# A change to a kernel

A Trainium2 kernel in raw Bass. Each change is traced through the code before it is run; then its result is given, and at the end why.

## The inputs

From the reference program:

~~~python
kernel_name = 'mk_xattn_ffn_d1_seqx_r2_95a615'
~~~

The reference program's inputs, by name, type and shape:

~~~text
x: float32 [1, 4096, 512]
ctx_1024: float32 [1, 3202, 512]
L0_xattn_Wq: float32 [512, 512]
L0_xattn_bq: float32 [512]
L0_xattn_Wk: float32 [512, 512]
L0_xattn_bk: float32 [512]
L0_xattn_Wv: float32 [512, 512]
L0_xattn_bv: float32 [512]
L0_xattn_Wo: float32 [512, 512]
L0_xattn_bo: float32 [512]
L0_ffn_W_enc: float32 [512, 1024]
L0_ffn_b_enc: float32 [1024]
L0_ffn_W_s2c: float32 [1024, 64]
L0_ffn_b_s2c: float32 [64]
L0_ffn_Wr: float32 [64, 8]
L0_ffn_br: float32 [8]
L0_ffn_W1: float32 [8, 64, 512]
L0_ffn_b1: float32 [8, 512]
L0_ffn_W2: float32 [8, 512, 64]
L0_ffn_b2: float32 [8, 64]
L0_ffn_W_c2s: float32 [64, 1024]
L0_ffn_b_c2s: float32 [1024]
L0_ffn_W_dec: float32 [1024, 512]
L0_ffn_b_dec: float32 [512]
L0_ffn_ln_g: float32 [512]
L0_ffn_ln_b: float32 [512]
~~~

## The kernel

This version passes the check below. Parts that the changes do not touch are left out, as marked.

~~~python
from contextlib import ExitStack
import concourse.bass as bass
from concourse import mybir
F32 = mybir.dt.float32
F32R = mybir.dt.float32r
BF16 = mybir.dt.bfloat16
ALU = mybir.AluOpType
ACT = mybir.ActivationFunctionType
AX_X = mybir.AxisListType.X
P = 128
BLK = 512
NQ = 4096
NK = 3202
NK_PAD = 3584
D = 512
DC = D // P
H = 16
HD = 32
HG = P // HD
# ... lines 20 to 22 left out
QB = NQ // BLK
KB = NK_PAD // BLK
KT = -(-NK // P)
# ... lines 26 to 28 left out
FC = FH // P
M = 64
E = 8
EH = 512
EC = EH // P
def as_f32(ap):
    return ap.bitcast(F32)
# ... lines 36 to 38 left out
def hold(eng, sem, n, passed):
    if not isinstance(n, int) or n > 0:
        eng.wait_ge(sem, n)
        eng.sem_inc(passed, 1)
class Tools:
    def __init__(self, nc, ctx):
        self.nc, self.ctx = nc, ctx
    def sb(self, name, shape, dt=F32):
        return self.ctx.enter_context(self.nc.sbuf_tensor(name, shape, dt))
    def banks(self, n, name):
# ... lines 49 to 55 stand in the diff
        w_in = t.sb("kv_w_in", [P, 2, DC, D])
        wk_hi, wk_lo = t.sb("wk_hi", [P, DC, D], F32R), t.sb("wk_lo", [P, DC, D], F32R)
        wv_hi, wv_lo = t.sb("wv_hi", [P, DC, D], F32R), t.sb("wv_lo", [P, DC, D], F32R)
        bk_col = t.sb("bk_col", [P, DC])
        bv_all = t.sb("bv_all", [P, D])
        c_in = t.sb("c_in", [P, 2, DC, BLK])
        c_hi, c_lo = t.sb("c_hi", [P, 2, DC, BLK], F32R), t.sb("c_lo", [P, 2, DC, BLK], F32R)
        k_hi, k_lo = t.sb("k_hi", [P, 2, DC, BLK], F32R), t.sb("k_lo", [P, 2, DC, BLK], F32R)
        v_out = t.sb("v_out", [P, 2, DC, D])
        bank = t.banks(4, "kv_bank")
        passed = t.sem("kv_bias_loaded_sp_passed")
        bias_loaded = t.sem("kv_bias_loaded")
        w_loaded = [t.sem("wk_loaded"), t.sem("wv_loaded")]
        w_hi_ready, w_lo_ready = t.sem("kv_w_hi_ready"), t.sem("kv_w_lo_ready")
        c_loaded = [t.sem("c_loaded0"), t.sem("c_loaded1")]
        c_hi_ready, c_lo_ready = t.sem("c_hi_ready"), t.sem("c_lo_ready")
# ... lines 72 to 82 stand in the diff
            with eng.Fori(1, PAIRS) as i:
                for u in range(2):
                    body(2 * i + u, u, i, True)
            body(2 * PAIRS, 0, PAIRS, False)
        with nc.Block() as block:
            @block.sync
            def _(sp):
                sp.dma_start(w_in[:, 0], wkT.rearrange("(c p) n -> p c n", p=P)).then_inc(w_loaded[0], 16)
                sp.dma_start(c_in[:, 0], ctxT[:, 0:BLK].rearrange("(c p) n -> p c n", p=P)).then_inc(c_loaded[0], 16)
                sp.dma_start(w_in[:, 1], wvT.rearrange("(c p) n -> p c n", p=P)).then_inc(w_loaded[1], 16)
                def load_next(b, u, before, more):
                    if more:
# ... lines 95 to 116 stand in the diff
                    act.wait_ge(w_loaded[w], 16)
                    act.activation(hi[:, :, :], w_in[:, w], ACT.Copy).then_inc(w_hi_ready, 1)
                    if w == 0:
                        act.wait_ge(c_loaded[0], 16)
                        for c in range(DC):
                            act.activation(c_hi[:, 0, c], c_in[:, 0, c], ACT.Copy).then_inc(c_hi_ready, 1)
                def body(b, u, before, more):
                    for n in range(DC):
                        act.wait_ge(job_done, JOBS * b + n + 1)
# ... lines 126 to 132 stand in the diff
                            act.activation(c_hi[:, 1 - u, c], c_in[:, 1 - u, c], ACT.Copy).then_inc(c_hi_ready, 1)
                blocks(act, body)
            @block.vector
            def _(dve):
                dve.sem_inc(bank_free, 4)
                for w, (hi, lo) in enumerate(((wk_hi, wk_lo), (wv_hi, wv_lo))):
                    dve.wait_ge(w_hi_ready, w + 1)
                    dve.tensor_tensor(lo[:, :, :], w_in[:, w], as_f32(hi[:, :, :]), ALU.subtract).then_inc(w_lo_ready, 1)
                    if w == 0:
                        for c in range(DC):
                            dve.wait_ge(c_hi_ready, c + 1)
                            dve.tensor_tensor(c_lo[:, 0, c], c_in[:, 0, c], as_f32(c_hi[:, 0, c]), ALU.subtract).then_inc(c_lo_ready, 1)
                def body(b, u, before, more):
# ... lines 146 to 154 stand in the diff
                        dve.tensor_tensor(v_out[:, u, n], bank[n][:, :], bv_all[:, :], ALU.add).then_inc(bank_free, 1)
                        for c in range(2 * n, 2 * n + 2) if more and n < DC // 2 else ():
                            dve.wait_ge(c_hi_ready, DC * (b + 1) + c + 1)
                            dve.tensor_tensor(c_lo[:, 1 - u, c], c_in[:, 1 - u, c], as_f32(c_hi[:, 1 - u, c]),
                                              ALU.subtract).then_inc(c_lo_ready, 1)
                blocks(dve, body)
            @block.tensor
            def _(pe):
# ... lines 163 to 169 stand in the diff
                        first = True
# ... lines 171 to 195 stand in the diff
        var_eps = t.sb("q_var_eps", [P, 2, 4])
        rstd = t.sb("q_rstd", [P, 2, 4])
        xT_hi, xT_lo = t.sb("xT_hi", [P, 2, DC, BLK], F32R), t.sb("xT_lo", [P, 2, DC, BLK], F32R)
        q_hi, q_lo = t.sb("q_hi", [P, 2, DC, BLK], F32R), t.sb("q_lo", [P, 2, DC, BLK], F32R)
# ... lines 200 to 206 stand in the diff
        passed_dve = t.sem("q_dve_passed")
        rstd_ready, xn_ready = t.sem("q_rstd_ready"), t.sem("xn_ready")
# ... lines 209 to 215 stand in the diff
            def pair(i):
                for u in range(2):
                    process(2 * i + u, u, i, lambda: prepare(2 * i + u + 1, 1 - u, i + u))
            pair(0)
            with eng.Fori(1, PAIRS) as i:
                pair(i)
            process(2 * PAIRS, 0, PAIRS, lambda: prepare(2 * PAIRS + 1, 1, PAIRS))
            process(2 * PAIRS + 1, 1, PAIRS, None)
# ... lines 224 to 237 stand in the diff
                pool.dma_start(bq_col[:, :], bq).then_inc(bias_loaded, 16)
                def prepare(b, u, before):
                    pool.wait_ge(mv_ready, 4 * (b + 1))
                    pool.tensor_tensor(var_eps[:, u], mean_var[:, u, :, 1], eps[:, :], ALU.add).then_inc(eps_ready, 1)
                    pool.wait_ge(eps_ready, b + 1)
                    pool.tensor_tensor(rstd[:, u], var_eps[:, u], neg_half[:, 0:4], ALU.pow).then_inc(rstd_ready, 1)
                def process(b, u, before, prepare_next):
                    if prepare_next:
                        prepare_next()
                    cols = bass.ds(b * BLK, BLK)
                    pool.wait_ge(q_lo_ready, 4 + DC * (b + 1))
# ... lines 249 to 260 stand in the diff
                        act.activation(xT_hi[:, u, c], tbank[c][:, :], ACT.Copy).then_inc(xT_hi_ready, 1)
                def process(b, u, before, prepare_next):
                    for n in range(DC):
# ... lines 264 to 266 left out
                        if n == 0:
                            act.wait_ge(bias_loaded, 16)
                            reach(act, q_stored[u], 32 * before)
                        act.activation(q_hi[:, u, n], bank[n][:, :], ACT.Identity, bias=bq_col[:, n:n + 1]).then_inc(q_hi_ready, 1)
                blocks(act, prepare, process)
            @block.vector
# ... lines 273 to 286 stand in the diff
                        dve.wait_ge(xT_hi_ready, DC * b + c + 1)
                        dve.tensor_tensor(xT_lo[:, u, c], tbank[c][:, :], as_f32(xT_hi[:, u, c]), ALU.subtract).then_inc(xT_lo_ready, 1)
                def q_low(b, u, n):
                    dve.wait_ge(q_hi_ready, DC * b + n + 1)
                    dve.scalar_tensor_tensor(q_lo[:, u, n], bank[n][:, :], bq_col[:, n:n + 1], as_f32(q_hi[:, u, n]),
# ... lines 292 to 298 stand in the diff
                    dve.wait_ge(w_hi_ready, 1)
                    dve.tensor_tensor(wq_lo[:, :, :], w_in[:, :, :], as_f32(wq_hi[:, :, :]), ALU.subtract).then_inc(w_lo_ready, 1)
# ... lines 301 to 307 stand in the diff
                        normalise(b + 1, 1 - u)
                    q_low(b, u, 1)
# ... lines 310 to 313 left out
                blocks(dve, first, process)
            @block.tensor
            def _(pe):
                def prepare(b, u, before):
                    pe.wait_ge(xn_ready, 4 * (b + 1))
                    reach(pe, xT_lo_ready, DC * b)
                    for c in range(DC):
                        for k in range(4):
                            mm = pe.transpose(tbank[c][:, k * P:(k + 1) * P], xn[:, u, k, c * P:(c + 1) * P], ident[:, :])
                        mm.then_inc(xT_done, 1)
                def process(b, u, before, prepare_next):
                    for n in range(DC):
# ... lines 326 to 331 left out
                        for c in range(DC):
                            cols = slice(n * P, (n + 1) * P)
                            for k, (w, xx) in enumerate(((wq_hi, xT_hi), (wq_hi, xT_lo), (wq_lo, xT_hi))):
                                mm = pe.matmul(bank[n][:, :], w[:, c, cols], xx[:, u, c],
                                               start=(c == 0 and k == 0), stop=(c == DC - 1 and k == 2))
                        mm.then_inc(job_done, 1)
                blocks(pe, prepare, process)
R_HI, R_MID, R_LO, R_MAX = 0, HD, 2 * HD, 3 * HD
R_END = R_MAX + 2 * HG
SLOTS = 6
QBUFS = 4
K_RING = 8
CHAINS = 2
S_RING, M_BANKS = 3, 4
# ... lines 346 to 350 left out
ST = len(STEPS)
FIRST_STEP = [STEPS.index((j, 0)) for j in range(QB)] + [ST]
# ... lines 353 to 358 left out
def key_slot(g, c):
    return (KB * g + c) % K_RING * BLK
# ... lines 361 to 403 left out
    t, at = 0, []
    for S, (g, s, j, kt) in enumerate(ALL_STEPS):
# ... lines 406 to 424 left out
def wanted():
    at = work_axis()
# ... lines 427 to 439 left out
    when, now = [], 0
# ... lines 441 to 443 left out
    return at, [job for job, _, _ in jobs], lead, when
def schedule():
    at, jobs, lead, when = wanted()
# ... lines 447 to 473 left out
    for S, (_, _, j, kt) in enumerate(ALL_STEPS):
        places.append([])
        for k, item in enumerate(ORDER[S % 2]):
            first = len(ring)
# ... lines 478 to 486 left out
            while left and (len(ring) - first < 2 or S >= left[0][2]):
                early = left[0][1] - at[S][k]
# ... lines 489 to 492 left out
            places[-1].append(range(first, len(ring)))
    assert not left
# ... lines 495 to 506 stand in the diff
        part_sum, moved_sum = t.sb("part_sum", [P, 2, HG, BLK]), t.sb("moved_sum", [P, CHAINS, HG, BLK])
        row_max = t.sb("row_max", [P, 2, 4, HG, KB])
        max_terms = t.sb("max_terms", [P, 4, HG, 2])
        neg_parts = t.sb("neg_parts", [P, 4, R_END], BF16)
        o_sb = t.sb("o_sb", [P, 2, BLK])
        den, rden_col = t.sb("den", [P, BLK]), t.sb("rden_col", [P, BLK // HD])
        s_bank = t.banks(S_RING, "s_bank")
        m_bank = t.banks(M_BANKS, "m_bank")
        [o_bank] = t.banks(1, "o_bank")
# ... lines 516 to 523 stand in the diff
        max_rows = [t.sem(f"max_rows{i}") for i in range(QBUFS)]
        s_done = t.sem("s_done")
        exp_done = t.sem("exp_done")
# ... lines 527 to 531 left out
        TILES = HG * ST
# ... lines 533 to 536 left out
        with nc.Block() as block:
            @block.sync
            def _(sp):
                def load_q(g, j):
                    for row, src in ((R_HI, qT_hi), (R_MID, qT_lo), (R_LO, qT_hi)):
                        sp.dma_start(as_f32(q_sb[j % QBUFS][row:row + HD, :, :]),
# ... lines 543 to 569 stand in the diff
                    if BANK_JOBS[p][0] == "rows":
                        spread_rows(*BANK_JOBS[p][1:])
                for S, (g, s, j, kt) in enumerate(ALL_STEPS):
                    if kt == 0 and S:
                        hold(sp, s_done, HG * S, passed)
                        if j == 0:
                            load_q(g, QBUFS - 1)
                            if g < NG - 1:
                                load_k(g + 1, 0)
# ... lines 579 to 584 stand in the diff
                    if j == QB - 1 and kt in range(4, KT, 4) and g < NG - 1:
                        hold(sp, s_done, HG * S, passed)
                        load_k(g + 1, kt // 4)
                        hold(sp, p_used, S, passed)
                        load_v(g + 1, kt // 4 - 1)
                    for places in PLACES[S]:
                        for p in places:
                            if BANK_JOBS[p][0] == "rows":
                                spread_rows(*BANK_JOBS[p][1:])
            @block.gpsimd
            def _(pool):
                pool.memset(ones[:, :], 1.0).then_inc(const_ready, 1)
                pool.memset(neg_parts[:, :, :], 0.0).then_inc(const_ready, 1)
                pool.memset(max_terms[:, :, :, :], 0.0).then_inc(const_ready, 1)
# ... lines 599 to 632 left out
            def _(act):
                def copy_block(g, j):
                    reach(act, p_used, ST * g + FIRST_STEP[j + 1])
                    reach(act, a_stored[j % 2], 16 * (QB // 2 * g + j // 2))
                    act.activation(o_sb[:, j % 2], o_bank[:, :], ACT.Copy).then_inc(o_copied, 1)
                def store_block(g, j):
                    reach(act, a_ready, QB * g + j + 1)
                    act.dma_start(aT[g * P:(g + 1) * P, j * BLK:(j + 1) * BLK], o_sb[:, j % 2]).then_inc(a_stored[j % 2], 16)
                def max_to_rows(p, g, j):
                    reach(act, maxT_done, QB * g + j + 1)
                    q_rows = q_sb[j % QBUFS][R_MAX:R_END]
                    act.activation(q_rows[:, 0], m_bank[p % M_BANKS][R_MAX:R_END, :], ACT.Copy).then_inc(row_copied, 1)
# ... lines 645 to 661 left out
                for S, (g, s, j, kt) in enumerate(ALL_STEPS):
                    q0, rows = first_query(j, kt), key_rows(kt)
                    reuse_slot(S - SLOTS)
                    for item, places in zip(ORDER[S % 2], PLACES[S]):
                        if item in range(HG):
                            reach(act, s_done, HG * S + item + 1)
                            act.activation(pT[0:rows, slot(S), item, q0:], s_bank[(HG * S + item) % S_RING][0:rows, q0:],
# ... lines 669 to 674 left out
                copy_block(NG - 1, QB - 1)
                store_block(NG - 1, QB - 1)
                for i in range(2):
# ... lines 678 to 687 stand in the diff
                    dve.tensor_reduce(row_max[:, j % 2, r, h, c:c + 1], m_bank[p % M_BANKS][:, 0:n], AX_X, ALU.max
                                      ).then_inc(unit_max, 1)
                    if i == len(UNITS[j]) - 1:
                        negate(g, j)
                def negate(g, j):
# ... lines 693 to 700 left out
                    dve.tensor_reduce(neg_parts[:, :, R_MAX:R_END:2], blocks, AX_X, ALU.max, negate=True).then_inc(neg_ready, 1)
# ... lines 702 to 709 left out
                def invert(g, j):
                    reach(dve, den_taken, QB * g + j + 1)
                    reach(dve, rden_ready, QB * g + j)
                    dve.reciprocal(rden_col[:, :], den[:, 0:BLK:HD]).then_inc(rden_col_ready, 1)
                def spread(g, j):
                    reach(dve, rden_col_ready, QB * g + j + 1)
                    dve.transpose(den[:, :], rden_col[:, :].unsqueeze(2).to_broadcast([P, BLK // HD, HD])).then_inc(rden_ready, 1)
# ... lines 717 to 730 left out
                consume([len(BANK_JOBS) - 1])
                invert(NG - 1, QB - 1)
# ... lines 733 to 739 stand in the diff
                    kind, g, j, *i = BANK_JOBS[p - M_BANKS]
                    if kind == "unit":
                        reach(pe, unit_max, units_through(g, j, *i))
                    elif kind == "rows":
# ... lines 744 to 754 left out
                def unit(p, g, j, i):
# ... lines 756 to 761 left out
                    at = key_slot(g, c)
                    out = m_bank[p % M_BANKS]
                    mm = pe.matmul(out[:, 0:n], q_sb[j % QBUFS][0:R_MAX, h, r * P:(r + 1) * P], k_sb[0:R_MAX, h, at:at + n],
                                   start=True, stop=not masked)
                    if masked:
                        mm = pe.matmul(out[:, first_masked:n], ident_b[:, :], mask[:, 0:masked], start=False, stop=True)
                    mm.then_inc(unit_done, 1)
                def transpose_max(p, g, j):
                    reach(pe, neg_ready, 2 * (QB * g + j + 1))
                    bank_free(p)
                    for r in range(4):
                        mm = pe.matmul(m_bank[p % M_BANKS][0:R_END, r * P:(r + 1) * P], neg_parts[:, r], ident_b[:, :],
                                       start=True, stop=True)
                    mm.then_inc(maxT_done, 1)
                def denominators(p, g, j):
# ... lines 777 to 787 left out
                    for kt in range(end + 1):
                        if adder(j, kt) == "matmul":
                            q0, rows = first_query(j, kt), key_rows(kt)
                            for h in range(HG):
                                mm = pe.matmul(out[h][:, q0:], ones[0:rows, :], pT[0:rows, slot(ST * g + FIRST_STEP[j] + kt), h, q0:],
                                               start=False, stop=kt == end)
                    mm.then_inc(block_done, 1)
                def scores(S, h):
# ... lines 796 to 802 left out
                    at = key_column(g, kt)
                    mm = pe.matmul(out[:, q0:], k_sb[0:R_END, h, at:at + P], q_sb[j % QBUFS][0:R_END, h, q0:],
                                   start=True, stop=kt < 4 * j)
                    if kt >= 4 * j:
                        mm = pe.matmul(out[:, q0:q0 + P], ident_b[:, :], maskT[:, :], start=False, stop=True)
                    mm.then_inc(s_done, 1)
                def weigh_values(S):
                    g, s, j, kt = ALL_STEPS[S]
                    q0, rows = first_query(j, kt), key_rows(kt)
# ... lines 812 to 816 left out
                    for h in range(HG):
                        mm = pe.matmul(o_bank[h * HD:(h + 1) * HD, q0:], v_sb[0:rows, kt, h * HD:(h + 1) * HD],
                                       pT[0:rows, slot(S), h, q0:], start=kt == 0, stop=kt == key_tiles(j) - 1)
                    mm.then_inc(p_used, 1)
# ... lines 821 to 834 left out
def project_output(nc, x, aT, wo, wo_loaded, bo, ident, neg_half, eps, x1_dram, xT_hi, xT_lo, raw, later_weights):
    ctx = ExitStack()
    with ctx:
# ... lines 838 to 841 left out
        x_in = t.sb("o_x_in", [P, 2, 4, D])
        x1 = t.sb("x1", [P, 4, D])
        xn = t.sb("o_xn", [P, 2, 4, D])
        stats = t.sb("o_stats", [P, 2, 4, 6])
        mean_var = t.sb("o_mean_var", [P, 2, 4, 2])
        var_eps = t.sb("o_var_eps", [P, 2, 4])
        rstd = t.sb("o_rstd", [P, 2, 4])
        t_hi, t_lo = t.sb("t_hi", [P, DC, BLK], F32R), t.sb("t_lo", [P, DC, BLK], F32R)
        bank, tbank = t.banks(4, "o_job_bank"), t.banks(4, "o_tbank")
        passed = t.sem("wo_loaded_sp_passed")
        bias_loaded, piece_loaded = t.sem("o_bias_loaded"), t.sem("piece_loaded")
        w_hi_ready, w_lo_ready = t.sem("wo_hi_ready"), t.sem("wo_lo_ready")
        a_loaded = [t.sem("a_loaded0"), t.sem("a_loaded1")]
        x_loaded = [t.sem("o_x_loaded0"), t.sem("o_x_loaded1")]
# ... lines 856 to 858 left out
        stats_ready, passed_dve = t.sem("o_stats_ready"), t.sem("o_dve_passed")
# ... lines 860 to 863 left out
        PAIRS = QB // 2 - 1
# ... lines 865 to 884 left out
        with nc.Block() as block:
            @block.sync
            def _(sp):
                def load_piece(n):
                    hold(sp, w_lo_ready, n + 1, passed)
                    stage, src, _, _ = later_weights[n]
                    sp.dma_start(stage, src).then_inc(piece_loaded, 16)
# ... lines 892 to 1012 left out
PAIR = E // 2
GATE_AT = 2 * EC + 4
JOBS = FC + E * EC + PAIR + FC
RING = 4
AHEAD = 5
# ... lines 1018 to 1029 left out
def feed_forward(nc, xT_hi, xT_lo, x1_dram, w, we_hi, we_lo, wd_hi, wd_lo, w1_parts, hT, ident, neg_half, eps, out):
    ctx = ExitStack()
    with ctx:
# ... lines 1033 to 1050 left out
        same, first1, first2, gate = (t.sb(n, [P, 4, E]) for n in ("same", "first1", "first2", "gate"))
# ... lines 1052 to 1058 left out
        stats, mean_var = t.sb("f_stats", [P, 4, 6]), t.sb("f_mean_var", [P, 4, 2])
        var_eps, rstd = t.sb("f_var_eps", [P, 4]), t.sb("f_rstd", [P, 4])
        ring, acc = t.banks(RING, "ring"), t.banks(4, "acc")
        small_loaded, w1_loaded = t.sem("small_loaded"), [t.sem("w1_loaded0"), t.sem("w1_loaded1")]
        built, const_ready = t.sem("f_built"), t.sem("f_const_ready")
        w1_hi_ready, w1_lo_ready = t.sem("w1_hi_ready"), t.sem("w1_lo_ready")
        x_loaded = [t.sem("f_x_loaded0"), t.sem("f_x_loaded1")]
        passed = t.sem("f_x1_loaded_sp_passed")
# ... lines 1067 to 1078 left out
        stats_ready, scaled, passed_dve = t.sem("f_stats_ready"), t.sem("scaled"), t.sem("f_dve_passed")
# ... lines 1080 to 1090 left out
        with nc.Block() as block:
# ... lines 1092 to 1286 left out
            def _(pe):
# ... lines 1288 to 1290 left out
                def encode(dst, m, u):
# ... lines 1292 to 1296 left out
                    mm.then_inc(ring_done, 1)
                def body(b, u, before, last):
                    def bank(job):
                        n = PLACE[last][job]
                        pe.wait_ge(ring_free, JOBS * b + n + 1)
                        return ring[n % RING]
                    def to_cont(m):
# ... lines 1304 to 1309 left out
                        pe.wait_ge(ring_free, RING + JOBS * b + place + 1)
                        mm = pe.matmul(acc[0][:, :], ws[:, m].rearrange("p a b -> p (a b)"), sT[:, m], start=m == 0, stop=m == FC - 1)
                        mm.then_inc(s_used, 1)
                    def encode_next(m):
                        if not last:
                            if m == 0:
                                pe.wait_ge(x_loaded[1 - u], 32 * (before + u + 1))
# ... lines 1317 to 1325 left out
                    def hidden(k):
# ... lines 1327 to 1334 left out
                        mm.then_inc(ring_done, 1)
                    def expert_out(q):
                        p, c = q // EC, q % EC
                        pe.wait_ge(ring_free, RING + JOBS * b + PLACE[last]["w1", 2 * q + 1] + 1)
# ... lines 1339 to 1343 left out
                        mm.then_inc(h_used, 1)
                    def router():
                        pe.wait_ge(c_f_ready, b + 1)
                        for k in range(4):
                            mm = pe.matmul(acc[1][:, k * E:(k + 1) * E], c_f[:, k * P:(k + 1) * P], wr[:, :], start=True, stop=True)
                        mm.then_inc(logits_done, 1)
                    def spread_gates():
                        encode_next(1)
                        pe.wait_ge(gate_ready, b + 1)
                        for k in range(4):
                            mm = pe.transpose(acc[1][0:E, k * P:(k + 1) * P], gate[:, k], ident[:, :])
                        mm.then_inc(gT_done, 1)
# ... lines 1356 to 1375 left out
                    def decode(m):
                        pe.wait_ge(sp_lo_ready, 2 + FC * b + m + 1)
                        for k in range(4):
                            rows = slice(k * P, (k + 1) * P)
                            for n, (a, ww) in enumerate(((sp_hi, wd_hi), (sp_hi, wd_lo), (sp_lo, wd_hi))):
                                mm = pe.matmul(acc[k][:, :], a[:, m % 2, rows], ww[:, m], start=(m == 0 and n == 0),
                                               stop=(m == FC - 1 and n == 2))
                        mm.then_inc(sp_used, 1)
# ... lines 1384 to 1391 left out
                pe.wait_ge(x_loaded[0], 32)
# ... lines 1393 to 1396 left out
                pe.wait_ge(const_ready, 2)
                blocks(pe, body)
def decoder_layer(nc, a):
    ctx = ExitStack()
    with ctx:
# ... lines 1402 to 1404 left out
        kT_hi, kT_lo = scratch("kT_hi", (D, NK_PAD), F32), scratch("kT_lo", (D, NK_PAD), F32)
        v_dram = scratch("v_dram", (NK_PAD, D), F32)
        qT_hi, qT_lo = scratch("qT_hi", (D, NQ), F32), scratch("qT_lo", (D, NQ), F32)
        aT = scratch("aT", (D, NQ), F32)
        x1 = scratch("x1_dram", (NQ, D), F32)
        nT_hi, nT_lo = scratch("nT_hi", (D, NQ), F32), scratch("nT_lo", (D, NQ), F32)
        ident, ident_b = t.sb("ident", [P, P]), t.sb("ident_b", [P, P], BF16)
        mask, maskT = t.sb("mask", [P, P], BF16), t.sb("maskT", [P, P], BF16)
        head_rows = t.sb("head_rows", [P, HG])
        neg_half, eps = t.sb("neg_half", [P, 4]), t.sb("eps", [P, 4])
        built = t.sem("const_built")
        with nc.Block() as block:
            @block.gpsimd
            def _(pool):
                for m in (ident, ident_b, mask, maskT):
                    pool.memset(m[:, :], 0.0).then_inc(built, 1)
                pool.memset(head_rows[:, :], 1.0).then_inc(built, 1)
                pool.memset(neg_half[:, :], -0.5).then_inc(built, 1)
                pool.memset(eps[:, :], EPS).then_inc(built, 1)
                pool.wait_ge(built, 7)
                for m in (ident, ident_b):
                    pool.affine_select(out=m[:, :], in_=m[:, :], compare_op=ALU.not_equal, fill=1.0, base=0,
                                       pattern=[[-1, P]], channel_multiplier=1).then_inc(built, 1)
                pool.affine_select(out=mask[:, :], in_=mask[:, :], compare_op=ALU.is_ge, fill=MASKED, base=0,
                                   pattern=[[-1, P]], channel_multiplier=1).then_inc(built, 1)
                pool.affine_select(out=maskT[:, :], in_=maskT[:, :], compare_op=ALU.is_ge, fill=MASKED, base=0,
                                   pattern=[[1, P]], channel_multiplier=-1).then_inc(built, 1)
                pool.affine_select(out=head_rows[:, :], in_=head_rows[:, :], compare_op=ALU.is_ge, fill=0.0, base=-R_MAX,
                                   pattern=[[-2, HG]], channel_multiplier=1).then_inc(built, 1)
# ... lines 1434 to 1446 stand in the diff
        assert E == 2 * DC and EH == D == BLK and RING == DC and FH == 2 * D
        pieces = []
        for i in range(2):
            half = slice(i * DC // 2, (i + 1) * DC // 2)
            pieces.append((raw[:, :, :].rearrange("p (c h) n -> p c (h n)", h=2),
                           a["W_enc"][i * D // 2:(i + 1) * D // 2, :].rearrange("(c p) n -> p c n", p=P),
                           we_hi[:, half, :], we_lo[:, half, :]))
        for i in range(2):
            half = slice(i * FC // 2, (i + 1) * FC // 2)
            pieces.append((raw[:, :, :], a["W_dec"][i * FH // 2:(i + 1) * FH // 2, :].rearrange("(c p) n -> p c n", p=P),
# ... lines 1457 to 1459 left out
def kernel(**inputs):
# ... lines 1461 to 1464 left out
    ctxT = np.zeros((D, NK_PAD), i["ctx_1024"].dtype)
# ... lines 1466 to 1482 left out
~~~

## The check

Each version is built for the chip and then run in the instruction-level simulator with its race detector on. The run must end, and the outputs must be finite and agree with the reference within bounds. A version can fail by a data race, a semaphore race, a deadlock, NaN or inf, wrong values, a read of memory that it has not written, or a refusal by the build. The simulator fills memory that was never written with NaN and refuses most reads of bytes that still belong to an earlier tile. The race detector takes semaphore waits and drains, with what follows from them, as order. Queue order serves between TensorE's matmuls and transposes, except in the row-tile case below; on another engine it does not order a compute instruction's write after an earlier compute instruction's read, whatever the distance. It also counts as data races, when nothing orders them, two engines on one PSUM bank and 32-partition quadrant, reads included; two matmuls from different row tiles of one tiling mode into one bank and quadrant; and two Pool instructions in which different Q7 cores both read or both write the same 16 partitions, the cores being counted from each operand's start partition. A wait on an engine's compute instruction covers its earlier compute instructions. Most reads of SBUF or PSUM bytes last written under another tensor's name are refused, padding included.

## Change 1, to the kernel above

~~~diff
--- before.py
+++ after.py
@@ -49,7 +49,7 @@
         return [self.ctx.enter_context(self.nc.psum_tensor(f"{name}{i}", [P, BLK], F32)) for i in range(n)]
     def sem(self, name):
         return self.ctx.enter_context(self.nc.semaphore(name))
-def project_keys_values(nc, ctxT, wkT, wvT, bk, bv, kT_hi, kT_lo, v_dram):
+def project_keys_values(nc, ctxT, wkT, wvT, bk, bv, kT_hi, kT_lo, v_dram, k_stored, v_stored, load_ahead):
     ctx = ExitStack()
     with ctx:
         t = Tools(nc, ctx)
@@ -72,11 +72,11 @@
         job_done = t.sem("kv_job_done")
         k_hi_ready = t.sem("k_hi_ready")
         bank_free = t.sem("kv_bank_free")
-        k_stored = [t.sem("k_stored0"), t.sem("k_stored1")]
-        v_stored = [t.sem("v_stored0"), t.sem("v_stored1")]
         JOBS = 2 * DC
         PAIRS = (KB - 1) // 2
         assert KB == 2 * PAIRS + 1
+        N_LAST = KT * P - (KB - 1) * BLK
+        assert N_LAST == 2 * P
         def blocks(eng, body):
             body(0, 0, 0, True)
             body(1, 1, 0, True)
@@ -95,22 +95,22 @@
                         hold(sp, c_lo_ready, DC * b, passed)
                         sp.dma_start(c_in[:, 1 - u], ctxT[:, bass.ds((b + 1) * BLK, BLK)].rearrange(
                             "(c p) n -> p c n", p=P)).then_inc(c_loaded[1 - u], 16)
+                    else:
+                        load_ahead(sp)
                 blocks(sp, load_next)
             @block.gpsimd
             def _(pool):
                 pool.dma_start(bk_col[:, :], bk).then_inc(bias_loaded, 16)
                 pool.dma_start(bv_all[:, :], bv.partition_broadcast(P)).then_inc(bias_loaded, 16)
                 def store(b, u, before, more):
-                    cols = bass.ds(b * BLK, BLK)
+                    n = BLK if more else N_LAST
+                    cols = bass.ds(b * BLK, n)
                     pool.wait_ge(bank_free, 4 + JOBS * b + DC)
-                    pool.dma_start(kT_hi[:, cols].rearrange("(c p) n -> p c n", p=P), as_f32(k_hi[:, u])).then_inc(k_stored[u], 16)
-                    pool.dma_start(kT_lo[:, cols].rearrange("(c p) n -> p c n", p=P), as_f32(k_lo[:, u])).then_inc(k_stored[u], 16)
-                    pool.wait_ge(bank_free, 4 + JOBS * b + 2 * DC)
-                    pool.dma_start(v_dram[cols, :].rearrange("(t p) n -> p t n", p=P), v_out[:, u]).then_inc(v_stored[u], 16)
+                    pool.dma_start(kT_hi[:, cols].rearrange("(c p) n -> p c n", p=P), as_f32(k_hi[:, u, :, 0:n])).then_inc(k_stored[u], 16)
+                    pool.dma_start(kT_lo[:, cols].rearrange("(c p) n -> p c n", p=P), as_f32(k_lo[:, u, :, 0:n])).then_inc(k_stored[u], 16)
+                    pool.wait_ge(bank_free, 4 + JOBS * b + DC + n // P)
+                    pool.dma_start(v_dram[cols, :].rearrange("(t p) n -> p t n", p=P), v_out[:, u, 0:n // P]).then_inc(v_stored[u], 16)
                 blocks(pool, store)
-                for u in range(2):
-                    pool.wait_ge(k_stored[u], 32 * (PAIRS + 1 - u))
-                    pool.wait_ge(v_stored[u], 16 * (PAIRS + 1 - u))
             @block.scalar
             def _(act):
                 for w, hi in enumerate((wk_hi, wv_hi)):
@@ -126,7 +126,8 @@
                         if n == 0:
                             act.wait_ge(bias_loaded, 32)
                             reach(act, k_stored[u], 32 * before)
-                        act.activation(k_hi[:, u, n], bank[n][:, :], ACT.Identity, bias=bk_col[:, n:n + 1]).then_inc(k_hi_ready, 1)
+                        w = BLK if more else N_LAST
+                        act.activation(k_hi[:, u, n, 0:w], bank[n][:, 0:w], ACT.Identity, bias=bk_col[:, n:n + 1]).then_inc(k_hi_ready, 1)
                     if more:
                         act.wait_ge(c_loaded[1 - u], 16 * (before + 1 + u))
                         for c in range(DC):
@@ -146,9 +147,10 @@
                     dve.wait_ge(bias_loaded, 32)
                     for n in range(DC):
                         dve.wait_ge(k_hi_ready, DC * b + n + 1)
-                        dve.scalar_tensor_tensor(k_lo[:, u, n], bank[n][:, :], bk_col[:, n:n + 1], as_f32(k_hi[:, u, n]),
+                        w = BLK if more else N_LAST
+                        dve.scalar_tensor_tensor(k_lo[:, u, n, 0:w], bank[n][:, 0:w], bk_col[:, n:n + 1], as_f32(k_hi[:, u, n, 0:w]),
                                                  ALU.add, ALU.subtract).then_inc(bank_free, 1)
-                    for n in range(DC):
+                    for n in range(DC if more else N_LAST // P):
                         dve.wait_ge(job_done, JOBS * b + DC + n + 1)
                         if n == 0:
                             reach(dve, v_stored[u], 16 * before)
@@ -163,7 +165,8 @@
                 pe.wait_ge(w_lo_ready, 1)
                 def body(b, u, before, more):
                     pe.wait_ge(c_lo_ready, DC * (b + 1))
-                    for n in range(JOBS):
+                    w = BLK if more else N_LAST
+                    for n in range(JOBS if more else DC + N_LAST // P):
                         pe.wait_ge(bank_free, JOBS * b + n + 1)
                         if n == DC:
                             pe.wait_ge(w_lo_ready, 2)
@@ -171,25 +174,26 @@
                         for c in range(DC):
                             if n < DC:
                                 cols = slice(n * P, (n + 1) * P)
-                                terms = [(wk_hi[:, c, cols], c_hi[:, u, c]), (wk_hi[:, c, cols], c_lo[:, u, c]),
-                                         (wk_lo[:, c, cols], c_hi[:, u, c])]
+                                terms = [(wk_hi[:, c, cols], c_hi[:, u, c, 0:w]), (wk_hi[:, c, cols], c_lo[:, u, c, 0:w]),
+                                         (wk_lo[:, c, cols], c_hi[:, u, c, 0:w])]
                             else:
                                 cols = slice((n - DC) * P, (n - DC + 1) * P)
                                 terms = [(c_hi[:, u, c, cols], wv_hi[:, c]), (c_hi[:, u, c, cols], wv_lo[:, c]),
                                          (c_lo[:, u, c, cols], wv_hi[:, c])]
                             for k, (lhsT, rhs) in enumerate(terms):
-                                mm = pe.matmul(bank[n % DC][:, :], lhsT, rhs, start=first, stop=(c == DC - 1 and k == 2))
+                                out = bank[n % DC][:, 0:w] if n < DC else bank[n % DC][:, :]
+                                mm = pe.matmul(out, lhsT, rhs, start=first, stop=(c == DC - 1 and k == 2))
                                 first = False
                         mm.then_inc(job_done, 1)
                 blocks(pe, body)
-def project_queries(nc, x, wqT, bq, ident, neg_half, eps, qT_hi, qT_lo):
+def project_queries(nc, x, bq, ident, neg_half, eps, qT_hi, qT_lo, w_in, x_first, first_loaded, q_stored, fill_rows, spread_rows, load_first):
     ctx = ExitStack()
     with ctx:
         t = Tools(nc, ctx)
-        w_in = t.sb("q_w_in", [P, DC, D])
         wq_hi, wq_lo = t.sb("wq_hi", [P, DC, D], F32R), t.sb("wq_lo", [P, DC, D], F32R)
         bq_col = t.sb("bq_col", [P, DC])
         x_in = t.sb("x_in", [P, 2, 4, D])
+        x_of = lambda b, u: x_first if isinstance(b, int) and b == 0 else x_in[:, u]
         xn = t.sb("xn", [P, 2, 4, D])
         stats = t.sb("q_stats", [P, 2, 4, 6])
         mean_var = t.sb("q_mean_var", [P, 2, 4, 2])
@@ -200,7 +204,7 @@
         bank = t.banks(4, "q_bank")
         tbank = t.banks(4, "q_tbank")
         passed = t.sem("q_bias_loaded_sp_passed")
-        bias_loaded, w_loaded = t.sem("q_bias_loaded"), t.sem("wq_loaded")
+        bias_loaded = t.sem("q_bias_loaded")
         w_hi_ready, w_lo_ready = t.sem("wq_hi_ready"), t.sem("wq_lo_ready")
         x_loaded = [t.sem("x_loaded0"), t.sem("x_loaded1")]
         stats_ready, mv_ready, eps_ready = t.sem("q_stats_ready"), t.sem("q_mv_ready"), t.sem("q_eps_ready")
@@ -209,7 +213,6 @@
         xT_done = t.sem("xT_done")
         xT_hi_ready, xT_lo_ready = t.sem("xT_hi_ready"), t.sem("xT_lo_ready")
         job_done, q_hi_ready, q_lo_ready = t.sem("q_job_done"), t.sem("q_hi_ready"), t.sem("q_lo_ready")
-        q_stored = [t.sem("q_stored0"), t.sem("q_stored1")]
         PAIRS = QB // 2 - 1
         def blocks(eng, prepare, process):
             prepare(0, 0, 0)
@@ -224,14 +227,15 @@
         with nc.Block() as block:
             @block.sync
             def _(sp):
-                sp.dma_start(w_in[:, :, :], wqT.rearrange("(c p) n -> p c n", p=P)).then_inc(w_loaded, 16)
                 def process(b, u, before, prepare_next):
                     if prepare_next:
                         hold(sp, xn_ready, 4 * b, passed)
                         sp.dma_start(x_in[:, 1 - u], x[bass.ds((b + 1) * BLK, BLK), :].rearrange(
                             "(t p) n -> p t n", p=P)).then_inc(x_loaded[1 - u], 16)
+                    if isinstance(b, int) and b == 2 * PAIRS:
+                        load_first(sp)
                 def first(b, u, before):
-                    sp.dma_start(x_in[:, 0], x[0:BLK, :].rearrange("(t p) n -> p t n", p=P)).then_inc(x_loaded[0], 16)
+                    spread_rows(sp)
                 blocks(sp, first, process)
             @block.gpsimd
             def _(pool):
@@ -249,12 +253,11 @@
                     pool.dma_start(qT_hi[:, cols].rearrange("(c p) n -> p c n", p=P), as_f32(q_hi[:, u])).then_inc(q_stored[u], 16)
                     pool.dma_start(qT_lo[:, cols].rearrange("(c p) n -> p c n", p=P), as_f32(q_lo[:, u])).then_inc(q_stored[u], 16)
                 blocks(pool, prepare, process)
-                for u in range(2):
-                    pool.wait_ge(q_stored[u], 32 * (QB // 2))
             @block.scalar
             def _(act):
-                act.wait_ge(w_loaded, 16)
+                act.wait_ge(first_loaded[0], 16)
                 act.activation(wq_hi[:, :, :], w_in[:, :, :], ACT.Copy).then_inc(w_hi_ready, 1)
+                fill_rows(act)
                 def prepare(b, u, before):
                     for c in range(DC):
                         act.wait_ge(xT_done, DC * b + c + 1)
@@ -273,14 +276,14 @@
             def _(dve):
                 def normalise_stats(b, u):
                     for k in range(4):
-                        dve.bn_stats(stats[:, u, k], x_in[:, u, k]).then_inc(stats_ready, 1)
+                        dve.bn_stats(stats[:, u, k], x_of(b, u)[:, k]).then_inc(stats_ready, 1)
                     hold(dve, stats_ready, 4 * (b + 1), passed_dve)
                     for k in range(4):
                         dve.bn_aggr(mean_var[:, u, k], stats[:, u, k]).then_inc(mv_ready, 1)
                 def normalise(b, u):
                     dve.wait_ge(rstd_ready, b + 1)
                     for k in range(4):
-                        dve.tensor_scalar(xn[:, u, k], x_in[:, u, k], mean_var[:, u, k, 0:1], rstd[:, u, k:k + 1],
+                        dve.tensor_scalar(xn[:, u, k], x_of(b, u)[:, k], mean_var[:, u, k, 0:1], rstd[:, u, k:k + 1],
                                           ALU.subtract, ALU.mult).then_inc(xn_ready, 1)
                 def low_parts(b, u):
                     for c in range(DC):
@@ -292,7 +295,7 @@
                                              ALU.add, ALU.subtract).then_inc(q_lo_ready, 1)
                 def first(b, u, before):
                     dve.sem_inc(q_lo_ready, 4)
-                    dve.wait_ge(x_loaded[0], 16)
+                    dve.wait_ge(first_loaded[1], 16)
                     normalise_stats(0, 0)
                     normalise(0, 0)
                     low_parts(0, 0)
@@ -301,7 +304,7 @@
                     dve.wait_ge(bias_loaded, 16)
                 def process(b, u, before, prepare_next):
                     if prepare_next:
-                        dve.wait_ge(x_loaded[1 - u], 16 * (before + 1 + u))
+                        dve.wait_ge(x_loaded[1 - u], 16 * (before + 1))
                         normalise_stats(b + 1, 1 - u)
                     q_low(b, u, 0)
                     if prepare_next:
@@ -495,12 +498,23 @@
     ring.append(("denominators", NG - 1, QB - 1))
     return ring, range(lead), places
 BANK_JOBS, FIRST_JOBS, PLACES = schedule()
-def attend(nc, qT_hi, qT_lo, kT_hi, kT_lo, v_dram, aT, ident_b, mask, maskT, head_rows, load_weights):
+def load_keys(sp, kT_hi, kT_lo, k_sb, k_loaded, g, c):
+    n = min(BLK, KT * P - c * BLK)
+    at = key_slot(g, c)
+    for row, src in ((R_HI, kT_hi), (R_MID, kT_hi), (R_LO, kT_lo)):
+        sp.dma_start(as_f32(k_sb[row:row + HD, :, at:at + n]),
+                     src[bass.ds(g * P, P), c * BLK:c * BLK + n].rearrange("(h d) n -> d h n", d=HD)
+                     ).then_inc(k_loaded[at // BLK], 16)
+def load_values(sp, v_dram, v_sb, v_loaded, g, c):
+    n = min(BLK, KT * P - c * BLK)
+    sp.dma_start(v_sb[:, 4 * c:4 * c + n // P, :],
+                 v_dram[c * BLK:c * BLK + n, bass.ds(g * P, P)].rearrange("(t p) n -> p t n", p=P)
+                 ).then_inc(v_loaded[c], 16)
+def attend(nc, qT_hi, qT_lo, kT_hi, kT_lo, v_dram, aT, ident_b, mask, maskT, load_weights, k_sb, v_sb, k_loaded, v_loaded,
+           rows_spread, q_stored):
     ctx = ExitStack()
     with ctx:
         t = Tools(nc, ctx)
-        k_sb = t.sb("k_sb", [P, HG, K_RING * BLK], F32R)
-        v_sb = t.sb("v_sb", [P, KT, P])
         q_sb = [t.sb(f"q_sb{i}", [P, HG, BLK], F32R) for i in range(QBUFS)]
         pT = t.sb("pT", [P, SLOTS, HG, BLK])
         ones = t.sb("ones", [P, HD])
@@ -516,8 +530,6 @@
         passed = t.sem("att_sp_passed")
         const_ready = t.sem("att_const_ready")
         q_loaded = [t.sem(f"q_loaded{i}") for i in range(QBUFS)]
-        k_loaded = [t.sem(f"k_loaded{n}") for n in range(K_RING)]
-        v_loaded = [t.sem(f"v_loaded{c}") for c in range(KB)]
         unit_done, unit_max = t.sem("unit_done"), t.sem("unit_max")
         terms_ready, neg_ready = t.sem("max_terms_ready"), t.sem("neg_ready")
         maxT_done, row_copied = t.sem("maxT_done"), t.sem("max_row_copied")
@@ -543,27 +555,17 @@
                                      src[bass.ds(g * P, P), j * BLK:(j + 1) * BLK].rearrange("(h d) n -> d h n", d=HD)
                                      ).then_inc(q_loaded[j % QBUFS], 16)
                 def load_k(g, c):
-                    n = min(BLK, KT * P - c * BLK)
-                    at = key_slot(g, c)
-                    for row, src in ((R_HI, kT_hi), (R_MID, kT_hi), (R_LO, kT_lo)):
-                        sp.dma_start(as_f32(k_sb[row:row + HD, :, at:at + n]),
-                                     src[bass.ds(g * P, P), c * BLK:c * BLK + n].rearrange("(h d) n -> d h n", d=HD)
-                                     ).then_inc(k_loaded[at // BLK], 16)
+                    load_keys(sp, kT_hi, kT_lo, k_sb, k_loaded, g, c)
                 def load_v(g, c):
-                    n = min(BLK, KT * P - c * BLK)
-                    sp.dma_start(v_sb[:, 4 * c:4 * c + n // P, :],
-                                 v_dram[c * BLK:c * BLK + n, bass.ds(g * P, P)].rearrange("(t p) n -> p t n", p=P)
-                                 ).then_inc(v_loaded[c], 16)
+                    load_values(sp, v_dram, v_sb, v_loaded, g, c)
                 def spread_rows(g, j):
                     hold(sp, row_copied, QB * g + j + 1, passed)
                     rows = q_sb[j % QBUFS][R_MAX:R_END]
                     sp.dma_start(as_f32(rows[:, 1:HG]),
                                  as_f32(rows[:, 0:1]).to_broadcast([R_END - R_MAX, HG - 1, BLK])).then_inc(max_rows[j % QBUFS], 16)
-                for c in range(KB):
-                    if c < QBUFS:
-                        load_q(0, c)
-                    load_k(0, c)
-                    load_v(0, c)
+                for j in range(QBUFS):
+                    hold(sp, q_stored[j % 2], 32 * (j // 2 + 1), passed)
+                    load_q(0, j)
                 load_k(1, 0)
                 load_weights(sp)
                 for p in FIRST_JOBS:
@@ -579,6 +581,8 @@
                             hold(sp, p_used, S, passed)
                             load_v(g, KB - 1)
                         elif j + QBUFS - 1 < QB:
+                            if g == 0:
+                                hold(sp, q_stored[(j + QBUFS - 1) % 2], 32 * ((j + QBUFS - 1) // 2 + 1), passed)
                             load_q(g, j + QBUFS - 1)
                         elif g < NG - 1:
                             load_q(g + 1, j + QBUFS - 1 - QB)
@@ -678,10 +682,7 @@
                     act.wait_ge(a_stored[i], 16 * NG * QB // 2)
             @block.vector
             def _(dve):
-                for h in range(HG):
-                    dve.tensor_copy(k_sb[R_MAX:R_END, h, :], head_rows[R_MAX:R_END, h:h + 1].to_broadcast([R_END - R_MAX, K_RING * BLK])
-                                    ).then_inc(const_ready, 1)
-                dve.wait_ge(const_ready, 3 + HG)
+                dve.wait_ge(const_ready, 3)
                 def take_max(p, g, j, i):
                     r, h, c, n, _, _ = UNITS[j][i]
                     reach(dve, unit_done, units_through(g, j, i))
@@ -733,7 +734,8 @@
                 spread(NG - 1, QB - 1)
             @block.tensor
             def _(pe):
-                pe.wait_ge(const_ready, 3 + HG)
+                pe.wait_ge(const_ready, 3)
+                pe.wait_ge(rows_spread, 16 * HG)
                 def bank_free(p):
                     if p < M_BANKS:
                         return
@@ -1434,13 +1436,45 @@
                 pool.wait_ge(built, 12)
                 pool.affine_select(out=head_rows[:, :], in_=head_rows[:, :], compare_op=ALU.is_ge, fill=0.0, base=R_MAX + 1,
                                    pattern=[[2, HG]], channel_multiplier=-1).then_inc(built, 1)
-        project_keys_values(nc, a["ctxT"], a["wkT"], a["wvT"], a["bk"], a["bv"], kT_hi, kT_lo, v_dram)
-        project_queries(nc, a["x"], a["wqT"], a["bq"], ident, neg_half, eps, qT_hi, qT_lo)
         raw = t.sb("raw", [P, DC, D])
         wo_loaded = t.sem("wo_loaded")
-        def load_weights(sp):
-            sp.dma_start(raw[:, :, :], a["woT"].rearrange("(c p) n -> p c n", p=P)).then_inc(wo_loaded, 16)
-        attend(nc, qT_hi, qT_lo, kT_hi, kT_lo, v_dram, aT, ident_b, mask, maskT, head_rows, load_weights)
+        k_stored, v_stored, q_stored = ([t.sem(f"{n}_stored{u}") for u in range(2)] for n in "kvq")
+        k_loaded = [t.sem(f"k_loaded{n}") for n in range(K_RING)]
+        v_loaded = [t.sem(f"v_loaded{c}") for c in range(KB)]
+        first_loaded = [t.sem("wq_loaded"), t.sem("x_first_loaded")]
+        rows_filled, rows_spread = t.sem("max_selectors_filled"), t.sem("max_selectors_spread")
+        passed = t.sem("first_keys_sp_passed")
+        attention = ExitStack()
+        with attention:
+            v_sb = attention.enter_context(nc.sbuf_tensor("v_sb", [P, KT, P], F32))
+            x_first = v_sb[:, 0:4 * DC, :].rearrange("p (t c) n -> p t (c n)", c=DC)
+            def load_query_inputs(sp):
+                sp.dma_start(raw[:, :, :], a["wqT"].rearrange("(c p) n -> p c n", p=P)).then_inc(first_loaded[0], 16)
+                sp.dma_start(x_first, a["x"][0:BLK, :].rearrange("(t p) n -> p t n", p=P)).then_inc(first_loaded[1], 16)
+            project_keys_values(nc, a["ctxT"], a["wkT"], a["wvT"], a["bk"], a["bv"], kT_hi, kT_lo, v_dram, k_stored, v_stored,
+                                load_query_inputs)
+            k_sb = attention.enter_context(nc.sbuf_tensor("k_sb", [P, HG, K_RING * BLK], F32R))
+            def fill_rows(act):
+                act.activation(k_sb[R_MAX:R_END, :, 0:BLK], head_rows[R_MAX:R_END, :].unsqueeze(2).to_broadcast([R_END - R_MAX, HG, BLK]),
+                               ACT.Copy).then_inc(rows_filled, 1)
+            def spread_rows(sp):
+                hold(sp, rows_filled, 1, passed)
+                for h in range(HG):
+                    rows = as_f32(k_sb[R_MAX:R_END, h]).rearrange("p (c n) -> p c n", n=BLK)
+                    sp.dma_start(rows[:, 1:K_RING], rows[:, 0:1].to_broadcast([R_END - R_MAX, K_RING - 1, BLK])).then_inc(rows_spread, 16)
+            def load_first_keys(sp):
+                for u in range(2):
+                    hold(sp, k_stored[u], 32 * (KB // 2 + 1 - u), passed)
+                    hold(sp, v_stored[u], 16 * (KB // 2 + 1 - u), passed)
+                for c in range(KB):
+                    load_keys(sp, kT_hi, kT_lo, k_sb, k_loaded, 0, c)
+                    load_values(sp, v_dram, v_sb, v_loaded, 0, c)
+            project_queries(nc, a["x"], a["bq"], ident, neg_half, eps, qT_hi, qT_lo, raw, x_first, first_loaded, q_stored,
+                            fill_rows, spread_rows, load_first_keys)
+            def load_weights(sp):
+                sp.dma_start(raw[:, :, :], a["woT"].rearrange("(c p) n -> p c n", p=P)).then_inc(wo_loaded, 16)
+            attend(nc, qT_hi, qT_lo, kT_hi, kT_lo, v_dram, aT, ident_b, mask, maskT, load_weights, k_sb, v_sb, k_loaded, v_loaded,
+                   rows_spread, q_stored)
         we_hi, we_lo = t.sb("we_hi", [P, DC, FH], F32R), t.sb("we_lo", [P, DC, FH], F32R)
         wd_hi, wd_lo = t.sb("wd_hi", [P, FC, D], F32R), t.sb("wd_lo", [P, FC, D], F32R)
         wo_w1 = t.sb("wo_w1", [P, E, EH], F32R)
~~~

### Trace

1. Hunks in order.
- `project_keys_values`: `k_stored`, `v_stored` come from the caller, and `load_ahead` is new.
- `N_LAST` is introduced for the last key block.
- SP calls `load_ahead` in its last trip.
- Pool stores are narrowed, and its final waits on `k_stored` and `v_stored` go.
- ACT, DVE and PE are narrowed to `w` and to fewer jobs.
- `project_queries`: `raw` serves as `w_in` and `x_first` as block 0. `wq_loaded` and the first load move out. The SP loads keys at b = 6, the `q_stored` waits at the end go, ACT fills rows, and `x_loaded` counts change.
- `attend`: `k_sb`, `v_sb` and their loads come from outside, with new `q_stored` holds and a `rows_spread` wait.
- `decoder_layer`: new allocations and closures. `v_sb` is entered before the key projection and `k_sb` after it.

2. Narrowing. KT = ceil(3202/128) = 26, KB = 7, so N_LAST = 3328 − 3072 = 256 and the assert holds. The last block has 4 key jobs and 2 value jobs. PE waits `bank_free >= 48 + n + 1`, n to 5. DVE gives 4 initially, 48 from blocks 0 to 5, then 4 + 2. Pool waits 4+48+4 = 56 and then 58, and DVE reaches exactly 58. DVE's `job_done` waits are 53 and 54, and PE gives 54. `load_keys(c=6)` reads 256 columns and `load_values` 256 rows, all stored. The counts close.

3. Query inputs. SP in the key block issues loads into `raw` and into `v_sb[:, 0:16, :]`, 8192 B of its 13312 B. Neither overlaps key-phase buffers, being entered earlier and still open. ACT waits `first_loaded[0] >= 16`, DVE `first_loaded[1] >= 16`. `x_of(0, 0)` is `x_first`, and every other b gives `x_in`. The shape is [128, 4, 512] in both. This closes.

4. `x_loaded`. At b=0, u=0, `x_loaded[1]` gets its first 16 and DVE waits 16*(0+1). At b=1, u=1, `x_loaded[0]` gets its first 16, since the initial load is gone, and DVE waits 16. In the loop i=1, u=0 waits 32 on `x_loaded[1]`, and u=1 waits 32 on `x_loaded[0]`. At b=6, before=3, the wait on `x_loaded[1]` is 64, its fourth load. The new formula matches.

5. Can loading `v_sb` overwrite `x_first` too early? At b = 6 SP has already held `xn_ready >= 24`. Block 0's normalisation gives the first 4. The write is ordered after the reads.

6. Selector rows. ACT writes `k_sb[96:104, :, 0:512]`, and SP holds `rows_filled >= 1`. Four DMAs copy chunk 0 to chunks 1..7, and PE waits `rows_spread >= 64`. Key loads write partitions 0..95 only. Start partition 96 is a quadrant start, and the copied values are ones and zeros. ACT needs `first_loaded[0]`, already issued in the previous block, so SP's hold forms no cycle.

7. DRAM reads. SP holds `k_stored[0] >= 128`, `v_stored[0] >= 64`, `k_stored[1] >= 96`, `v_stored[1] >= 48`: four even and three odd blocks, all complete. Key loading is ordered. For queries, j=0..3 hold 32, 32, 64, 64, and j=4..7 hold 96, 96, 128, 128 before loading. DRAM data is covered.

8. The removed waits also protected the SBUF sources of the stores. What else now orders the last DMA reads of `k_hi`, `k_lo` and `v_out` before those bytes are reused? The context closes on leaving the key function. Relative to its base, the old layout is `w_in` 0..16384, four weights to 49152, `bk_col` and `bv_all` to 51216, `c_in` to 67600, `c_hi` and `c_lo` to 100368. Then `k_hi` runs 100368..116752, `k_lo` to 133136 and `v_out` to 149520. Small padding moves these little.

9. The new layout from the same base: `k_sb` is 4·4096·4 = 65536 B, `wq_hi` and `wq_lo` reach 81920, `bq_col` 81936, `x_in` 98320, `xn` 98320..114704. Small arrays reach about 115024, `xT_hi` 131408 and `xT_lo` 147792. So `xn[:, 0]`, 98320..106512, overlaps `k_hi[:, 0]`, 100368..108560. The latter is the source of block 6's store, columns 0:256 of each chunk. `xT_hi` and `xT_lo` overlap `k_lo` and `v_out`.

10. Does any chain reach DVE's first `xn` write? Pool issues block 6's `kT_hi` DMA with `.then_inc(k_stored[u], 16)` and ends. DVE waits `first_loaded[1]`, `stats_ready` and `rstd_ready`. Pool's part of that chain waits `mv_ready` and `eps_ready`, never `k_stored[0] >= 128`. That wait first occurs on SP in `load_first_keys`, at b = 6, after `xn` of block 0 was written. The Trainium skill's DMA page gives the full completion semaphore as the evidence that a DMA is done. Pool's later instructions do not prove it, and an engine rendezvous at a Block's end covers issue rather than the asynchronous transfer. No printed wait closes this write after read.

11. The same question for `q_hi` and `q_lo`. They occupy 147792..180560, while `attend` puts four `q_sb` to 98304 and `pT` to 147456. `part_sum` and `moved_sum` follow in that area. The initial holds cover query blocks 0..3 only, so stores of blocks 6 and 7 may still read where sums are written. Some of those writers are left out, so this stays secondary.

12. Weighing: counts, values and space close. The certain gap in ordering is DVE writing `xn` (and ACT `xT_hi`) over bytes that the last key stores read, with no wait on their semaphores. The detector judges by order, whatever the timing. The remaining doubt is whether leaving a Block waits for DMAs, which no printed line shows. The forecast is a data race.

Verdict before the run: it fails with a data race (chance of passing: 27 in 100).

### Result

The version passed the check. It also gave the right result on a Trainium2 chip.

## Why change 1 passed

A near version failed with a data race:

~~~text
RaceCondition: Serialization hazard (Pool instruction with Q7 core 6 reading SBUF partitions 96-111 then Pool instruction with Q7 core 0 reading SBUF partitions 96-111): the earlier instruction is Pool instruction #45 and engine Pool is only synchronized with Pool instructions through #44 when the current instruction issues; two Q7 cores both reading, or both writing, the same 16 SBUF partitions at the same time can corrupt data and hang the Pool engine (seen on trn2 hardware). Make the Pool engine wait for the earlier instruction's completion before it issues the current one.
Earlier instruction:
[cut]
~~~

From that version to this one (the hunks that bear on the fault; 4 others are left out):

~~~diff
--- before.py
+++ after.py
@@ -236,5 +236,5 @@
                         load_first(sp)
                 def first(b, u, before):
-                    pass
+                    spread_rows(sp)
                 blocks(sp, first, process)
             @block.gpsimd
@@ -242,6 +242,4 @@
                 pool.dma_start(bq_col[:, :], bq).then_inc(bias_loaded, 16)
                 def prepare(b, u, before):
-                    if isinstance(b, int) and b == 1:
-                        fill_rows(pool)
                     pool.wait_ge(mv_ready, 4 * (b + 1))
                     pool.tensor_tensor(var_eps[:, u], mean_var[:, u, :, 1], eps[:, :], ALU.add).then_inc(eps_ready, 1)
@@ -260,4 +258,5 @@
                 act.wait_ge(first_loaded[0], 16)
                 act.activation(wq_hi[:, :, :], w_in[:, :, :], ACT.Copy).then_inc(w_hi_ready, 1)
+                fill_rows(act)
                 def prepare(b, u, before):
                     for c in range(DC):
@@ -737,5 +736,5 @@
             def _(pe):
                 pe.wait_ge(const_ready, 3)
-                pe.wait_ge(rows_filled, HG)
+                pe.wait_ge(rows_spread, 16 * HG)
                 def bank_free(p):
                     if p < M_BANKS:
@@ -1456,8 +1455,12 @@
                                 load_query_inputs)
             k_sb = attention.enter_context(nc.sbuf_tensor("k_sb", [P, HG, K_RING * BLK], F32R))
-            def fill_rows(pool):
+            def fill_rows(act):
+                act.activation(k_sb[R_MAX:R_END, :, 0:BLK], head_rows[R_MAX:R_END, :].unsqueeze(2).to_broadcast([R_END - R_MAX, HG, BLK]),
+                               ACT.Copy).then_inc(rows_filled, 1)
+            def spread_rows(sp):
+                hold(sp, rows_filled, 1, passed)
                 for h in range(HG):
-                    pool.tensor_copy(k_sb[R_MAX:R_END, h, :], head_rows[R_MAX:R_END, h:h + 1].to_broadcast([R_END - R_MAX, K_RING * BLK])
-                                     ).then_inc(rows_filled, 1)
+                    rows = as_f32(k_sb[R_MAX:R_END, h]).rearrange("p (c n) -> p c n", n=BLK)
+                    sp.dma_start(rows[:, 1:K_RING], rows[:, 0:1].to_broadcast([R_END - R_MAX, K_RING - 1, BLK])).then_inc(rows_spread, 16)
             def load_first_keys(sp):
                 for u in range(2):
~~~

The near version filled the selector rows on Pool. Its `fill_rows(pool)` ran in `prepare` at b = 1, right after `prepare(0)`, whose last Pool compute is the `ALU.pow` into `rstd`. Its inputs `var_eps[:, u]` and `neg_half[:, 0:4]` start at partition 0, so core 6 reads partitions 96-111. The next compute, `pool.tensor_copy(k_sb[R_MAX:R_END, h, :], ...)`, reads `head_rows` from partition 96, so core 0 reads that group. No wait on `rstd_ready` stood between them. Instruction #45 is likely that `pow`, since the message does not name it. The rule comes from the message: Pool must wait for the earlier instruction.

Here ACT writes chunk 0 with `act.activation(k_sb[R_MAX:R_END, :, 0:BLK], ...)`, so this Pool pair is gone. SP holds `rows_filled` at 1 before four DMAs copy chunk 0 to chunks 1 to 7. PE waits `rows_spread` at `16 * HG` = 64. Key loads write only partitions 0 to 95.

The removed final Pool waits are the other risk. `load_first_keys` restores the DRAM order with 128 and 96 on `k_stored`, 64 and 48 on `v_stored`. For reuse of the SBUF sources no printed semaphore wait was found. The pass implies order from elsewhere, likely a drain at the `nc.Block()` exit, which is not printed.

The trace in hindsight. Step 10 went wrong. It said that "an engine rendezvous at a Block's end covers issue rather than the asynchronous transfer", with no code or skill page about the Block exit behind it, and step 12 turned that into the forecast. The overlap in step 9 recounts correctly: `xn[:, 0]` at 98320..106512 meets `k_hi[:, 0]` at 100368..108560. It is also true that no printed semaphore wait joins them. What was missing was the check's statement that drains count as order, which left the Block exit as an open question rather than a fault. The printed code does not show what that exit emits, so it could have lowered the confidence but not settled the point.

Step 11's second suspicion, late `q_hi` and `q_lo` stores, stands in the passing version too. The detector reported no race there, so it was not a fault under the check.

Step 6 checked values and the SP and PE waits, but never asked why the fill is on ACT plus DMA. No step compared Pool start partitions.

To carry over. When a fill of rows starting at partition 96 is added near Pool work that starts at partition 0, check which engine runs it and whether Pool waits between the two. When final DMA waits are removed, list both the DRAM readers and the reused SBUF sources, and leave the Block exit as a doubt unless its behaviour is known.
